# A change to a kernel

A Trainium2 kernel in raw Bass. Each change is traced through the code before it is run; then its result is given, and at the end why.

## The kernel

This version passes the check below.

~~~python
from contextlib import ExitStack
import concourse.bass as bass
from concourse import mybir
F32 = mybir.dt.float32
F32R = mybir.dt.float32r
I32 = mybir.dt.int32
ALU = mybir.AluOpType
ACT = mybir.ActivationFunctionType
P = 128
DMA = 16
LOOKED_UP = 7
TILES_PER_TURN = 4
ROW_SLOTS = 2
GROUP = 4
QUADS = 4
ONEHOT_SLOTS = 4
def features_by_way(table_rows):
    by_size = sorted(range(len(table_rows)), key=lambda f: (table_rows[f], f))
    looked_up = sorted(by_size[:LOOKED_UP])
    return [f for f in range(len(table_rows)) if f not in looked_up], looked_up
def dlrm_tower(nc, x_t, ids, ids_looked, gathered, looked, w1, b1, w2, b2, w3, y_out):
    B = ids.shape[0]
    D = x_t.shape[0]
    NGATHER, NLOOK = len(gathered), len(looked)
    F = NGATHER + NLOOK
    NF = F + 1
    H1, H2 = w1.shape[1], w2.shape[1]
    N1, N2 = H1 // P, H2 // P
    TILES = B // P
    TURNS = TILES // TILES_PER_TURN
    TURN = TILES_PER_TURN * P
    HALF = 2 * P
    GROUPS = [list(range(f, min(f + GROUP, NGATHER))) for f in range(0, NGATHER, GROUP)]
    NG = len(GROUPS)
    BANK_SAMPLES = P // 2
    ROUNDS = BANK_SAMPLES // QUADS
    TABLE_P = 125
    CHUNKS = looked[0][1].shape[0] // TABLE_P
    ONEHOTS = NLOOK * CHUNKS
    assert D == P and TILES_PER_TURN == 4 and TILES % TILES_PER_TURN == 0 and NG % 2 == 1
    assert ROUNDS * F * 4 <= 2048 and CHUNKS % ONEHOT_SLOTS == 0
    assert all(table.shape[0] == TABLE_P * CHUNKS for _, table in looked)
    pair_row = [sum(F - r for r in range(i)) for i in range(F)]
    PAIRS = F * NF // 2
    k_rows = [min(P, PAIRS - k) for k in range(0, PAIRS, P)]
    KZ = len(k_rows)
    z_moves = []
    for i in range(F):
        at, j, end = pair_row[i], i, F
        while j < end:
            n = min(end - j, P - at % P)
            z_moves.append((i, j, n, at // P, at % P))
            at, j = at + n, j + n
    with ExitStack() as ctx:
        def sb(name, shape, dt=F32):
            return ctx.enter_context(nc.sbuf_tensor(name, shape, dt))
        def psum(name, shape):
            return ctx.enter_context(nc.psum_tensor(name, shape, F32))
        def sem(name):
            return ctx.enter_context(nc.semaphore(name))
        identity = sb("identity", [P, P])
        x_sb = sb("x_sb", [P, 2, HALF])
        idx_all = sb("idx_all", [P, TILES, F], I32)
        idx = sb("idx", [P, ROW_SLOTS, F], I32)
        rows = sb("rows", [P, ROW_SLOTS, NGATHER, D])
        emb = sb("emb", [P, TILES_PER_TURN, P, NF])
        dots = sb("dots", [P, F * HALF])
        h1 = sb("h1", [P, N1 * HALF])
        dots_ijs = dots[0:F, :].rearrange("i (j s) -> i j s", s=HALF)
        h1_nb = h1[:, :].rearrange("p (n b) -> p n b", b=HALF)
        z = sb("z", [P, KZ, HALF])
        w1_sb = sb("w1_sb", [P, KZ + 1, H1])
        w2_sb = sb("w2_sb", [P, N1, H2])
        w3_sb = sb("w3_sb", [P, N2])
        b1_sb = sb("b1_sb", [P, N1])
        b2_sb = sb("b2_sb", [P, N2])
        h2 = sb("h2", [P, N2, HALF])
        y_sb = sb("y_sb", [1, HALF])
        table_hi = sb("table_hi", [TABLE_P, NLOOK, CHUNKS * D], F32R)
        table_lo = sb("table_lo", [TABLE_P, NLOOK, CHUNKS * D], F32R)
        ids_sb = sb("ids_sb", [P, NLOOK, TURN], I32)
        row_of = sb("row_of", [P, CHUNKS])
        onehot = sb("onehot", [TABLE_P, ONEHOT_SLOTS, TURN], F32R)
        fit = F * HALF // (CHUNKS * D)
        raw = [(dots, k) if k < fit else (h1, k - fit) for k in range(NLOOK)]
        raw = [where[0:TABLE_P, k * CHUNKS * D:(k + 1) * CHUNKS * D] for where, k in raw]
        turned = [psum(f"turned{i}", [P, 512]) for i in range(2)]
        dot_ps = [psum(f"dot_ps{i}", [P, 512]) for i in range(2)]
        looked_ps = psum("looked_ps", [P, TURN])
        h1_ps = psum("h1_ps", [P, N1, HALF])
        h2_ps = psum("h2_ps", [P, N2, HALF])
        y_ps = h1_ps[0:1, 0, :]
        weights_in = sem("weights_in")
        x_in = [sem("x_in_even"), sem("x_in_odd")]
        identity_zero = sem("identity_zero")
        identity_ready = sem("identity_ready")
        row_of_ready = sem("row_of_ready")
        idx_in = sem("idx_in")
        idx_ready = sem("idx_ready")
        rows_in = [[sem(f"rows_in{v}_{g}") for g in range(NG)] for v in range(ROW_SLOTS)]
        table_in = [sem(f"table_in{k}") for k in range(NLOOK)]
        hi_ready = sem("hi_ready")
        lo_ready = sem("lo_ready")
        ids_in = sem("ids_in")
        onehot_ready = sem("onehot_ready")
        onehot_used = sem("onehot_used")
        looked_taken = sem("looked_taken")
        pool_steps = sem("pool_steps")
        sp_steps = sem("sp_steps")
        turned_full = sem("turned_full")
        emb_act = sem("emb_act")
        emb_dve = sem("emb_dve")
        emb_x = sem("emb_x")
        dots_full = [sem(f"dots_full{k}") for k in range(2)]
        dots_act = sem("dots_act")
        dots_dve = sem("dots_dve")
        z_in = sem("z_in")
        h1_full = sem("h1_full")
        h1_ready = sem("h1_ready")
        h2_full = sem("h2_full")
        h2_ready = sem("h2_ready")
        y_full = sem("y_full")
        y_ready = sem("y_ready")
        y_stored = [sem("y_stored_even"), sem("y_stored_odd")]
        def count(value):
            return not isinstance(value, int) or value > 0
        def tiles_before(turn, u):
            return turn * TILES_PER_TURN + u
        def halves_before(turn, u):
            return turn * (TILES_PER_TURN // 2) + u // 2
        def groups_before(turn, u, g):
            return turn * (TILES_PER_TURN * NG) + (u * NG + g)
        def even_groups_before(turn, u, g):
            return turn * (TILES_PER_TURN * NG // 2) + (u * NG + g + 1) // 2
        def odd_groups_before(turn, u, g):
            return turn * (TILES_PER_TURN * NG // 2) + (u * NG + g) // 2
        def is_even(u, g):
            return (u * NG + g) % 2 == 0
        block = ctx.enter_context(nc.Block())
        @block.sync
        def _(sp):
            def load_ids(turn):
                if count(turn):
                    sp.wait_ge(onehot_ready, turn * ONEHOTS)
                    sp.sem_inc(sp_steps, 1)
                sp.dma_start(ids_sb[:, :, :], ids_looked[:, bass.ds(turn * TURN, TURN)].partition_broadcast(P)) \
                    .then_inc(ids_in, DMA)
            def load_x(half, parity, wait=True):
                if wait:
                    sp.wait_ge(h1_full, (half - 1) * N1)
                    sp.sem_inc(sp_steps, 1)
                sp.dma_start(x_sb[:, parity, :], x_t[:, bass.ds(half * HALF, HALF)]).then_inc(x_in[parity], DMA)
            def move_pairs(half):
                sp.wait_ge(dots_act, half * 2 + 2)
                sp.wait_ge(dots_dve, half * 2 + 2)
                sp.sem_inc(sp_steps, 1)
                if count(half):
                    sp.wait_ge(h1_full, half * N1)
                for i, j, n, chunk, row in z_moves:
                    sp.dma_start(z[row:row + n, chunk, :], dots_ijs[i:i + 1, j:j + n, :]).then_inc(z_in, DMA)
            def store_y(half, parity):
                sp.wait_ge(y_ready, half + 1)
                sp.sem_inc(sp_steps, 1)
                sp.dma_start(y_out[:, bass.ds(half * HALF, HALF)], y_sb[:, :]).then_inc(y_stored[parity], DMA)
            sp.dma_start(idx_all[:, :, :], ids.rearrange("(t p) f -> p t f", p=P)).then_inc(idx_in, DMA)
            load_ids(0)
            load_x(0, 0, wait=False)
            load_x(1, 1, wait=False)
            for c, k in enumerate(k_rows):
                sp.dma_start(w1_sb[0:k, c, :], w1[c * P:c * P + k, :]).then_inc(weights_in, DMA)
            sp.dma_start(w1_sb[:, KZ, :], w1[PAIRS:PAIRS + D, :]).then_inc(weights_in, DMA)
            sp.dma_start(w2_sb[:, :, :], w2.rearrange("(c p) n -> p c n", p=P)).then_inc(weights_in, DMA)
            sp.dma_start(w3_sb[:, :], w3).then_inc(weights_in, DMA)
            sp.dma_start(b1_sb[:, :], b1).then_inc(weights_in, DMA)
            sp.dma_start(b2_sb[:, :], b2).then_inc(weights_in, DMA)
            move_pairs(0)
            with sp.Fori(1, TURNS) as turn:
                load_ids(turn)
                load_x(turn * 2, 0)
                store_y(turn * 2 - 2, 0)
                move_pairs(turn * 2 - 1)
                load_x(turn * 2 + 1, 1)
                store_y(turn * 2 - 1, 1)
                move_pairs(turn * 2)
            store_y(TURNS * 2 - 2, 0)
            move_pairs(TURNS * 2 - 1)
            store_y(TURNS * 2 - 1, 1)
            sp.wait_ge(y_stored[0], DMA * TURNS)
            sp.wait_ge(y_stored[1], DMA * TURNS)
        WEIGHTS = DMA * (KZ + 1 + 4)
        @block.gpsimd
        def _(pool):
            pool.memset(identity[:, :], 0.0).then_inc(identity_zero, 1)
            pool.wait_ge(identity_zero, 1)
            pool.affine_select(out=identity[:, :], in_=identity[:, :], compare_op=ALU.not_equal, fill=1.0,
                               base=0, pattern=[[-1, P]], channel_multiplier=1).then_inc(identity_ready, 1)
            pool.iota(row_of[:, :], pattern=[[1, CHUNKS]], base=0, channel_multiplier=CHUNKS,
                      allow_small_or_imprecise_dtypes=True).then_inc(row_of_ready, 1)
            def gather(turn, u):
                v = u % ROW_SLOTS
                if count(groups_before(turn, u - ROW_SLOTS, NG)):
                    pool.wait_ge(turned_full, groups_before(turn, u - ROW_SLOTS, NG))
                    pool.sem_inc(pool_steps, 1)
                pool.tensor_copy(idx[:, v, :], idx_all[:, tiles_before(turn, u), :]).then_inc(idx_ready, 1)
                pool.wait_ge(idx_ready, tiles_before(turn, u) + 1)
                pool.sem_inc(pool_steps, 1)
                for g, group in enumerate(GROUPS):
                    for n in group:
                        feature, table = gathered[n]
                        pool.indirect_dma_start(
                            out=rows[:, v, n, :], out_offset=None, in_=table,
                            in_offset=bass.IndirectOffsetOnAxis(ap=idx[:, v, feature:feature + 1], axis=0),
                        ).then_inc(rows_in[v][g], DMA)
            pool.wait_ge(idx_in, DMA)
            for u in range(TILES_PER_TURN):
                gather(0, u)
            with pool.Fori(1, TURNS) as turn:
                for u in range(TILES_PER_TURN):
                    gather(turn, u)
        @block.tensor
        def _(pe):
            def look_up(turn):
                for k in range(NLOOK):
                    if count(turn * NLOOK + k):
                        pe.wait_ge(looked_taken, turn * NLOOK + k)
                    if isinstance(turn, int):
                        pe.wait_ge(hi_ready, k + 1)
                        pe.wait_ge(lo_ready, k + 1)
                    for c in range(CHUNKS):
                        slot = onehot[:, c % ONEHOT_SLOTS, :]
                        pe.wait_ge(onehot_ready, turn * ONEHOTS + (k * CHUNKS + c + 1))
                        pe.matmul(looked_ps[:, :], table_hi[:, k, c * D:(c + 1) * D], slot,
                                  start=c == 0, stop=False)
                        last = pe.matmul(looked_ps[:, :], table_lo[:, k, c * D:(c + 1) * D], slot,
                                         start=False, stop=c == CHUNKS - 1)
                        last.then_inc(onehot_used, 1)
            def transpose_tile(turn, u):
                v = u % ROW_SLOTS
                for g, group in enumerate(GROUPS):
                    pe.wait_ge(rows_in[v][g], halves_before(turn, u) * (DMA * len(group)) + DMA * len(group))
                    if is_even(u, g):
                        bank, taken, before = turned[0], emb_act, even_groups_before(turn, u, g)
                    else:
                        bank, taken, before = turned[1], emb_dve, odd_groups_before(turn, u, g)
                    if count(before):
                        pe.wait_ge(taken, before)
                    for n, f in enumerate(group):
                        last = pe.transpose(bank[:, n * P:(n + 1) * P], rows[:, v, f, :], identity[:, :])
                    last.then_inc(turned_full, 1)
            def dot_tile(turn, u):
                if u == 0:
                    pe.wait_ge(looked_taken, turn * NLOOK + NLOOK)
                pe.wait_ge(emb_act, even_groups_before(turn, u, NG))
                pe.wait_ge(emb_dve, odd_groups_before(turn, u, NG))
                pe.wait_ge(emb_x, tiles_before(turn, u) + 1)
                for k, taken in enumerate((dots_act, dots_dve)):
                    before = tiles_before(turn, u)
                    if count(before):
                        pe.wait_ge(taken, before)
                    for r in range(ROUNDS):
                        for a in range(QUADS):
                            s = k * BANK_SAMPLES + r * QUADS + a
                            last = pe.matmul(dot_ps[k][32 * a:32 * a + F, r * F:(r + 1) * F],
                                             emb[:, u, s, 0:F], emb[:, u, s, 1:NF], start=True, stop=True)
                    last.then_inc(dots_full[k], 1)
            def mlp(half, parity):
                pe.wait_ge(z_in, half * (DMA * len(z_moves)) + DMA * len(z_moves))
                for n in range(N1):
                    for c, k in enumerate(k_rows):
                        pe.matmul(h1_ps[:, n, :], w1_sb[0:k, c, n * P:(n + 1) * P], z[0:k, c, :],
                                  start=c == 0, stop=False)
                    pe.matmul(h1_ps[:, n, :], w1_sb[:, KZ, n * P:(n + 1) * P], x_sb[:, parity, :],
                              start=False, stop=True).then_inc(h1_full, 1)
                for n in range(N2):
                    for c in range(N1):
                        if n == 0:
                            pe.wait_ge(h1_ready, half * N1 + c + 1)
                        last = pe.matmul(h2_ps[:, n, :], w2_sb[:, c, n * P:(n + 1) * P], h1_nb[:, c, :],
                                         start=c == 0, stop=c == N1 - 1)
                    last.then_inc(h2_full, 1)
                for c in range(N2):
                    pe.wait_ge(h2_ready, half * N2 + c + 1)
                    last = pe.matmul(y_ps, w3_sb[:, c:c + 1], h2[:, c, :], start=c == 0, stop=c == N2 - 1)
                last.then_inc(y_full, 1)
            pe.wait_ge(identity_ready, 1)
            look_up(0)
            for u in range(TILES_PER_TURN):
                transpose_tile(0, u)
                dot_tile(0, u)
                if u == 0:
                    pe.wait_ge(weights_in, WEIGHTS)
                if u == 2:
                    mlp(0, 0)
            with pe.Fori(1, TURNS) as turn:
                look_up(turn)
                for u in range(TILES_PER_TURN):
                    transpose_tile(turn, u)
                    dot_tile(turn, u)
                    if u == 0:
                        mlp(turn * 2 - 1, 1)
                    if u == 2:
                        mlp(turn * 2, 0)
            mlp(TURNS * 2 - 1, 1)
        def copy_group(eng, copy, turn, u, g, done):
            eng.wait_ge(turned_full, groups_before(turn, u, g) + 1)
            if g < 2:
                if count(turn):
                    eng.wait_ge(dots_full[1], tiles_before(turn - 1, u) + 1)
            group = GROUPS[g]
            source = turned[0 if is_even(u, g) else 1][:, 0:len(group) * P].rearrange("d (f s) -> d f s", s=P)
            target = emb[:, u, :, group[0]:group[-1] + 1].rearrange("d s f -> d f s")
            copy(target, source).then_inc(done, 1)
        def copy_dots(eng, copy, turn, u, k, done):
            eng.wait_ge(dots_full[k], tiles_before(turn, u) + 1)
            half = halves_before(turn, u)
            if u % 2 == 0 and count(half):
                eng.wait_ge(z_in, half * (DMA * len(z_moves)))
            first = (u % 2) * P + k * BANK_SAMPLES
            for a in range(QUADS):
                source = dot_ps[k][32 * a:32 * a + F, 0:ROUNDS * F].rearrange("i (r j) -> i j r", j=F)
                target = dots_ijs[:, :, first + a:first + BANK_SAMPLES:QUADS]
                last = copy(target, source)
            last.then_inc(done, 1)
        @block.scalar
        def _(act):
            def copy(target, source):
                return act.activation(target, source, ACT.Copy)
            def take_looked_up(turn):
                for k in range(NLOOK):
                    act.wait_ge(onehot_used, turn * ONEHOTS + (k + 1) * CHUNKS)
                    if k == 0 and count(turn):
                        act.wait_ge(dots_full[1], tiles_before(turn, 0))
                    source = looked_ps[:, :].rearrange("d (u s) -> d u s", s=P)
                    copy(emb[:, :, :, NGATHER + k], source).then_inc(looked_taken, 1)
            def tile(turn, u):
                for g in range(NG):
                    if is_even(u, g):
                        copy_group(act, copy, turn, u, g, emb_act)
                copy_dots(act, copy, turn, u, 0, dots_act)
            def mlp(turn, parity):
                half = turn * 2 + parity
                for n in range(N1):
                    act.wait_ge(h1_full, half * N1 + (n // 2 * 2 + 2))
                    act.activation(h1_nb[:, n, :], h1_ps[:, n, :], ACT.Relu,
                                   bias=b1_sb[:, n:n + 1]).then_inc(h1_ready, 1)
                for n in range(N2):
                    act.wait_ge(h2_full, half * N2 + (n // 2 * 2 + 2))
                    act.activation(h2[:, n, :], h2_ps[:, n, :], ACT.Relu,
                                   bias=b2_sb[:, n:n + 1]).then_inc(h2_ready, 1)
                act.wait_ge(y_full, half + 1)
                if count(turn + parity):
                    act.wait_ge(y_stored[1 - parity], (turn + parity) * DMA)
                act.activation(y_sb[:, :], y_ps, ACT.Copy).then_inc(y_ready, 1)
            for k, (_, table) in enumerate(looked):
                act.dma_start(raw[k], table.rearrange("(p c) d -> p (c d)", c=CHUNKS)).then_inc(table_in[k], DMA)
            for k in range(NLOOK):
                act.wait_ge(table_in[k], DMA)
                copy(table_hi[:, k, :], raw[k]).then_inc(hi_ready, 1)
            take_looked_up(0)
            for u in range(TILES_PER_TURN):
                tile(0, u)
                if u == 0:
                    act.wait_ge(weights_in, WEIGHTS)
                if u == 2:
                    mlp(0, 0)
            with act.Fori(1, TURNS) as turn:
                take_looked_up(turn)
                for u in range(TILES_PER_TURN):
                    tile(turn, u)
                    if u == 0:
                        mlp(turn - 1, 1)
                    if u == 2:
                        mlp(turn, 0)
            mlp(TURNS - 1, 1)
        @block.vector
        def _(dve):
            def copy(target, source):
                return dve.tensor_copy(target, source)
            def make_onehots(turn):
                dve.wait_ge(ids_in, turn * DMA + DMA)
                for n in range(ONEHOTS):
                    k, c = divmod(n, CHUNKS)
                    if isinstance(turn, int) and c == 0:
                        dve.wait_ge(hi_ready, k + 1)
                        dve.tensor_tensor(table_lo[:, k, :], raw[k], table_hi[:, k, :].bitcast(F32),
                                          ALU.subtract).then_inc(lo_ready, 1)
                    if count(turn * ONEHOTS + (n + 1 - ONEHOT_SLOTS)):
                        dve.wait_ge(onehot_used, turn * ONEHOTS + (n + 1 - ONEHOT_SLOTS))
                    dve.tensor_scalar(onehot[:, c % ONEHOT_SLOTS, :], ids_sb[0:TABLE_P, k, :],
                                      row_of[0:TABLE_P, c:c + 1], None, ALU.is_equal).then_inc(onehot_ready, 1)
            def tile(turn, u):
                dve.wait_ge(x_in[u // 2], turn * DMA + DMA)
                if count(turn):
                    dve.wait_ge(dots_full[1], tiles_before(turn - 1, u) + 1)
                copy(emb[:, u, :, F], x_sb[:, u // 2, (u % 2) * P:(u % 2 + 1) * P]).then_inc(emb_x, 1)
                for g in range(NG):
                    if not is_even(u, g):
                        copy_group(dve, copy, turn, u, g, emb_dve)
                copy_dots(dve, copy, turn, u, 1, dots_dve)
            dve.wait_ge(row_of_ready, 1)
            make_onehots(0)
            for u in range(TILES_PER_TURN):
                tile(0, u)
            with dve.Fori(1, TURNS) as turn:
                make_onehots(turn)
                for u in range(TILES_PER_TURN):
                    tile(turn, u)
def kernel(**inputs):
    import numpy as np
    import concourse.bacc as bacc
    from concourse.bass_utils import run_bass_kernel_spmd
    ids = np.asarray(inputs["ids"])
    n_samples, n_tables = ids.shape
    names = [f"tbl_{f}" for f in range(n_tables)]
    arrays = {name: np.ascontiguousarray(inputs[name]) for name in names + ["ids", "W_top2"]}
    gathered, looked_up = features_by_way([arrays[name].shape[0] for name in names])
    order = gathered + looked_up + [n_tables]
    row = {pair: n for n, pair in enumerate(zip(*np.triu_indices(n_tables + 1, k=1)))}
    pairs = [row[min(a, b), max(a, b)] for i, a in enumerate(order) for b in order[i + 1:]]
    w1 = np.asarray(inputs["W_top1"])
    arrays["w1"] = np.ascontiguousarray(w1[np.array(pairs + list(range(len(pairs), w1.shape[0])))])
    arrays["ids_looked"] = np.ascontiguousarray(ids.T[np.array(looked_up)])
    arrays["x_t"] = np.ascontiguousarray(np.asarray(inputs["r_dense_x"]).T)
    arrays["b1"] = np.ascontiguousarray(np.asarray(inputs["b_top1"]).reshape(-1, P).T)
    arrays["b2"] = np.ascontiguousarray(np.asarray(inputs["b_top2"]).reshape(-1, P).T)
    arrays["w3"] = np.ascontiguousarray(np.asarray(inputs["W_top3"]).reshape(-1, P).T)
    arrays = {f"in_{name}": a for name, a in arrays.items()}
    nc = bacc.Bacc("TRN2", target_bir_lowering=False, num_devices=1)
    d = {name: nc.dram_tensor(name, a.shape, mybir.dt.from_np(a.dtype), kind="ExternalInput").ap()
         for name, a in arrays.items()}
    y = nc.dram_tensor("y", (1, n_samples), F32, kind="ExternalOutput").ap()
    dlrm_tower(nc, d["in_x_t"], d["in_ids"], d["in_ids_looked"], [(f, d[f"in_tbl_{f}"]) for f in gathered],
               [(f, d[f"in_tbl_{f}"]) for f in looked_up], d["in_w1"], d["in_b1"], d["in_W_top2"], d["in_b2"],
               d["in_w3"], y)
    r = run_bass_kernel_spmd(nc, [arrays], core_ids=[0])
    return np.asarray(r.results[0]["y"]).reshape(n_samples, 1)
~~~

## The check

Each version is built for the chip and then run in the instruction-level simulator with its race detector on. The run must end, and the outputs must be finite and agree with the reference within bounds. A version can fail by a data race, a semaphore race, a deadlock, NaN or inf, wrong values, a read of memory that it has not written, or a refusal by the build. The simulator fills memory that was never written with NaN and refuses most reads of bytes that still belong to an earlier tile.

## Change 1, to the kernel above

~~~diff
--- before.py
+++ after.py
@@ -8,7 +8,7 @@
 ACT = mybir.ActivationFunctionType
 P = 128
 DMA = 16
-LOOKED_UP = 7
+LOOKED_UP = 6
 TILES_PER_TURN = 4
 ROW_SLOTS = 2
 GROUP = 4
@@ -18,6 +18,28 @@
     by_size = sorted(range(len(table_rows)), key=lambda f: (table_rows[f], f))
     looked_up = sorted(by_size[:LOOKED_UP])
     return [f for f in range(len(table_rows)) if f not in looked_up], looked_up
+def pair_blocks(features, chunk_rows):
+    shapes = []
+    def cover(first, n):
+        if n <= 4:
+            shapes.append((first, n - 1, first + 1, n - 1))
+            return
+        a = n // 2
+        for j in range(0, n - a, chunk_rows // a):
+            shapes.append((first, a, first + a + j, min(chunk_rows // a, n - a - j)))
+        cover(first, a)
+        cover(first + a, n - a)
+    cover(0, features)
+    shapes.sort(key=lambda b: -b[1] * b[3])
+    used, blocks = [], []
+    for i, n, j, m in shapes:
+        fits = [c for c in range(len(used)) if used[c] + n * m <= chunk_rows]
+        if not fits:
+            fits = [len(used)]
+            used.append(0)
+        blocks.append((i, n, j, m, fits[0], used[fits[0]]))
+        used[fits[0]] += n * m
+    return blocks, used
 def dlrm_tower(nc, x_t, ids, ids_looked, gathered, looked, w1, b1, w2, b2, w3, y_out):
     B = ids.shape[0]
     D = x_t.shape[0]
@@ -40,17 +62,9 @@
     assert D == P and TILES_PER_TURN == 4 and TILES % TILES_PER_TURN == 0 and NG % 2 == 1
     assert ROUNDS * F * 4 <= 2048 and CHUNKS % ONEHOT_SLOTS == 0
     assert all(table.shape[0] == TABLE_P * CHUNKS for _, table in looked)
-    pair_row = [sum(F - r for r in range(i)) for i in range(F)]
-    PAIRS = F * NF // 2
-    k_rows = [min(P, PAIRS - k) for k in range(0, PAIRS, P)]
+    z_moves, k_rows = pair_blocks(NF, P)
     KZ = len(k_rows)
-    z_moves = []
-    for i in range(F):
-        at, j, end = pair_row[i], i, F
-        while j < end:
-            n = min(end - j, P - at % P)
-            z_moves.append((i, j, n, at // P, at % P))
-            at, j = at + n, j + n
+    MOVED = DMA * len(z_moves)
     with ExitStack() as ctx:
         def sb(name, shape, dt=F32):
             return ctx.enter_context(nc.sbuf_tensor(name, shape, dt))
@@ -66,7 +80,7 @@
         emb = sb("emb", [P, TILES_PER_TURN, P, NF])
         dots = sb("dots", [P, F * HALF])
         h1 = sb("h1", [P, N1 * HALF])
-        dots_ijs = dots[0:F, :].rearrange("i (j s) -> i j s", s=HALF)
+        dots_ijs = [dots[first:first + F, :].rearrange("i (j s) -> i j s", s=HALF) for first in (0, 32)]
         h1_nb = h1[:, :].rearrange("p (n b) -> p n b", b=HALF)
         z = sb("z", [P, KZ, HALF])
         w1_sb = sb("w1_sb", [P, KZ + 1, H1])
@@ -150,14 +164,15 @@
                     sp.wait_ge(h1_full, (half - 1) * N1)
                     sp.sem_inc(sp_steps, 1)
                 sp.dma_start(x_sb[:, parity, :], x_t[:, bass.ds(half * HALF, HALF)]).then_inc(x_in[parity], DMA)
-            def move_pairs(half):
+            def move_pairs(half, parity):
                 sp.wait_ge(dots_act, half * 2 + 2)
                 sp.wait_ge(dots_dve, half * 2 + 2)
                 sp.sem_inc(sp_steps, 1)
                 if count(half):
                     sp.wait_ge(h1_full, half * N1)
-                for i, j, n, chunk, row in z_moves:
-                    sp.dma_start(z[row:row + n, chunk, :], dots_ijs[i:i + 1, j:j + n, :]).then_inc(z_in, DMA)
+                for i, n, j, m, chunk, row in z_moves:
+                    sp.dma_start(z[row:row + n * m, chunk, :], dots_ijs[parity][i:i + n, j - 1:j - 1 + m, :]) \
+                        .then_inc(z_in, DMA)
             def store_y(half, parity):
                 sp.wait_ge(y_ready, half + 1)
                 sp.sem_inc(sp_steps, 1)
@@ -168,22 +183,22 @@
             load_x(1, 1, wait=False)
             for c, k in enumerate(k_rows):
                 sp.dma_start(w1_sb[0:k, c, :], w1[c * P:c * P + k, :]).then_inc(weights_in, DMA)
-            sp.dma_start(w1_sb[:, KZ, :], w1[PAIRS:PAIRS + D, :]).then_inc(weights_in, DMA)
+            sp.dma_start(w1_sb[:, KZ, :], w1[KZ * P:KZ * P + D, :]).then_inc(weights_in, DMA)
             sp.dma_start(w2_sb[:, :, :], w2.rearrange("(c p) n -> p c n", p=P)).then_inc(weights_in, DMA)
             sp.dma_start(w3_sb[:, :], w3).then_inc(weights_in, DMA)
             sp.dma_start(b1_sb[:, :], b1).then_inc(weights_in, DMA)
             sp.dma_start(b2_sb[:, :], b2).then_inc(weights_in, DMA)
-            move_pairs(0)
+            move_pairs(0, 0)
             with sp.Fori(1, TURNS) as turn:
                 load_ids(turn)
                 load_x(turn * 2, 0)
+                move_pairs(turn * 2 - 1, 1)
                 store_y(turn * 2 - 2, 0)
-                move_pairs(turn * 2 - 1)
                 load_x(turn * 2 + 1, 1)
+                move_pairs(turn * 2, 0)
                 store_y(turn * 2 - 1, 1)
-                move_pairs(turn * 2)
+            move_pairs(TURNS * 2 - 1, 1)
             store_y(TURNS * 2 - 2, 0)
-            move_pairs(TURNS * 2 - 1)
             store_y(TURNS * 2 - 1, 1)
             sp.wait_ge(y_stored[0], DMA * TURNS)
             sp.wait_ge(y_stored[1], DMA * TURNS)
@@ -264,7 +279,7 @@
                                              emb[:, u, s, 0:F], emb[:, u, s, 1:NF], start=True, stop=True)
                     last.then_inc(dots_full[k], 1)
             def mlp(half, parity):
-                pe.wait_ge(z_in, half * (DMA * len(z_moves)) + DMA * len(z_moves))
+                pe.wait_ge(z_in, half * MOVED + MOVED)
                 for n in range(N1):
                     for c, k in enumerate(k_rows):
                         pe.matmul(h1_ps[:, n, :], w1_sb[0:k, c, n * P:(n + 1) * P], z[0:k, c, :],
@@ -287,19 +302,17 @@
             for u in range(TILES_PER_TURN):
                 transpose_tile(0, u)
                 dot_tile(0, u)
-                if u == 0:
-                    pe.wait_ge(weights_in, WEIGHTS)
-                if u == 2:
-                    mlp(0, 0)
+            pe.wait_ge(weights_in, WEIGHTS)
+            mlp(0, 0)
             with pe.Fori(1, TURNS) as turn:
                 look_up(turn)
                 for u in range(TILES_PER_TURN):
                     transpose_tile(turn, u)
                     dot_tile(turn, u)
-                    if u == 0:
+                    if u == 1:
                         mlp(turn * 2 - 1, 1)
-                    if u == 2:
-                        mlp(turn * 2, 0)
+                mlp(turn * 2, 0)
+            pe.wait_ge(y_ready, TURNS * 2 - 1)
             mlp(TURNS * 2 - 1, 1)
         def copy_group(eng, copy, turn, u, g, done):
             eng.wait_ge(turned_full, groups_before(turn, u, g) + 1)
@@ -313,12 +326,12 @@
         def copy_dots(eng, copy, turn, u, k, done):
             eng.wait_ge(dots_full[k], tiles_before(turn, u) + 1)
             half = halves_before(turn, u)
-            if u % 2 == 0 and count(half):
-                eng.wait_ge(z_in, half * (DMA * len(z_moves)))
+            if u % 2 == 0 and count(half - 1):
+                eng.wait_ge(z_in, (half - 1) * MOVED)
             first = (u % 2) * P + k * BANK_SAMPLES
             for a in range(QUADS):
                 source = dot_ps[k][32 * a:32 * a + F, 0:ROUNDS * F].rearrange("i (r j) -> i j r", j=F)
-                target = dots_ijs[:, :, first + a:first + BANK_SAMPLES:QUADS]
+                target = dots_ijs[u // 2][:, :, first + a:first + BANK_SAMPLES:QUADS]
                 last = copy(target, source)
             last.then_inc(done, 1)
         @block.scalar
@@ -359,18 +372,15 @@
             take_looked_up(0)
             for u in range(TILES_PER_TURN):
                 tile(0, u)
-                if u == 0:
-                    act.wait_ge(weights_in, WEIGHTS)
-                if u == 2:
-                    mlp(0, 0)
+            act.wait_ge(weights_in, WEIGHTS)
+            mlp(0, 0)
             with act.Fori(1, TURNS) as turn:
                 take_looked_up(turn)
                 for u in range(TILES_PER_TURN):
                     tile(turn, u)
-                    if u == 0:
+                    if u == 1:
                         mlp(turn - 1, 1)
-                    if u == 2:
-                        mlp(turn, 0)
+                mlp(turn, 0)
             mlp(TURNS - 1, 1)
         @block.vector
         def _(dve):
@@ -416,9 +426,17 @@
     gathered, looked_up = features_by_way([arrays[name].shape[0] for name in names])
     order = gathered + looked_up + [n_tables]
     row = {pair: n for n, pair in enumerate(zip(*np.triu_indices(n_tables + 1, k=1)))}
-    pairs = [row[min(a, b), max(a, b)] for i, a in enumerate(order) for b in order[i + 1:]]
-    w1 = np.asarray(inputs["W_top1"])
-    arrays["w1"] = np.ascontiguousarray(w1[np.array(pairs + list(range(len(pairs), w1.shape[0])))])
+    blocks, used = pair_blocks(n_tables + 1, P)
+    w_top1 = np.asarray(inputs["W_top1"])
+    w1 = np.zeros(((len(used) + 1) * P, w_top1.shape[1]), w_top1.dtype)
+    for i, n, j, m, chunk, first in blocks:
+        for a in range(n):
+            for b in range(m):
+                if i + a < j + b:
+                    pair = order[i + a], order[j + b]
+                    w1[chunk * P + first + a * m + b] = w_top1[row[min(pair), max(pair)]]
+    w1[len(used) * P:] = w_top1[len(row):]
+    arrays["w1"] = w1
     arrays["ids_looked"] = np.ascontiguousarray(ids.T[np.array(looked_up)])
     arrays["x_t"] = np.ascontiguousarray(np.asarray(inputs["r_dense_x"]).T)
     arrays["b1"] = np.ascontiguousarray(np.asarray(inputs["b_top1"]).reshape(-1, P).T)
~~~

### Trace

1. Hunks in order.
- `LOOKED_UP` 7 to 6: NGATHER, NLOOK, GROUPS, `rows`, `table_hi`/`table_lo`, `raw`.
- `pair_blocks`: new block cover of the pair triangle, packed into chunks.
- `z_moves, k_rows`, `MOVED`: new move list, KZ, `z_in` counts.
- `dots_ijs`: two views, partitions 0.. and 32.. of `dots`.
- `move_pairs(half, parity)`: 3-D source, `n * m` target rows.
- x weights read from `w1[KZ * P:...]`.
- SP order: moves before stores.
- PE and ACT: mlp(0) after all four tiles; in the loop after u == 1 and at turn end; new `pe.wait_ge(y_ready, TURNS * 2 - 1)`.
- `copy_dots`: waits one half less, target by `u // 2`.
- Host: w1 rebuilt with zero rows.

2. Sizes. The table count is not printed. `ROUNDS * F * 4 <= 2048` gives F <= 32; an F of 26 fits the code (NGATHER 19, NG 5 odd). It is used below as the likely number. New: NGATHER 20, five groups of 4, NG 5, still odd. CHUNKS 8 and N1 4 are likewise likely. `fit` = 26*256 // 1024 = 6, so all six raw tables lie in `dots`, none in `h1`. SBUF: `rows` grows 1 KiB per partition, each of the two tables shrinks 4 KiB. Net smaller.

3. Does `pair_blocks(27, 128)` cover each pair once? cover(0,27): a = 13, step 9: (0,13,13,9), (0,13,22,5). cover(0,13): (0,6,6,7). cover(13,14): (13,7,20,7). cover(0,6): (0,3,3,3), then (0,2,1,2), (3,2,4,2). cover(6,7): (6,3,9,4), (6,2,7,2), (9,3,10,3). cover(13,7): (13,3,16,4), (13,2,14,2), (16,3,17,3). cover(20,7): (20,3,23,4), (20,2,21,2), (23,3,24,3). Areas 117, 65, 42, 49, four 9s, three 12s, five 4s: 365. Leaves waste 3 each for three n = 4 leaves and 1 each for five n = 3 leaves, 14; 365 - 14 = 351 = 27*26/2. Exact.

4. Packing by size: 117 to chunk 0; 65 and 49 to chunk 1 (114); 42 to chunk 2; 12 to chunk 1 (126); 12, 12 to chunk 2 (66); 9 to chunk 0 (126); 9, 9, 9 to chunk 2 (93); five 4s to chunk 2 (113). `k_rows` = [126, 126, 113], KZ 3, no row gaps. `z[0:k, c, :]` therefore reads only moved rows, and `w1_sb[0:k, c, :]` only loaded ones. WEIGHTS counts KZ + 1 + 4 = 8 loads; eight are issued.

5. Values. PE writes rows i from `emb[..., 0:F]`, columns from `1:NF`, so column j-1 holds feature j. The move reads `i:i + n, j - 1:j - 1 + m`. Largest row 25, largest column 26-1 = 25: inside F. Block (0,2,1,2) includes (1,1), a dot product that is computed and finite, met by a zero row since `i + a < j + b` is false. The host writes row `first + a * m + b`; element order of the source [n, m, 256] onto [n*m, 256] is the same. `w1` has 512 rows, `w1[384:512]` is the 128 x rows from `w_top1[len(row):]`. The values agree.

6. Is the move legal? Source dim 0 steps partitions, j steps 256 elements inside the partition, as the Trainium skill's DMA rules ask of an SBUF side. The shapes differ: [13, 9, 256] against [117, 256]. The old line had [1, n, 256] against [n, 256], so rank equality is not demanded, but a comparison after dropping ones would now differ. The Trainium skill does not say what the builder compares. This remains as residual risk. The engine count by its divisor rule is 13 for that block, and completion still adds 16.

7. Engine writes at partitions 32 to 57: start 32, 26 rows, one quadrant; one tensor input from PSUM. Legal for ACT and DVE.

8. Raw tables lie in `dots[0:125]`, which covers both views. ACT's first write follows `dots_full[0]`, after PE `look_up(0)` waited `lo_ready` up to 6; DVE's reads are therefore over. DVE writes after `hi_ready` 6. Closed.

9. Reuse of dots. Turn 1, u = 0: half 2, waits `z_in` >= 1*MOVED: move 0, last reader of view 0. u = 2: half 3, waits 2*MOVED: move 1, last reader of view 1. Turn 0, u = 2: half - 1 = 0, no wait, first use of view 1. Middle turn t: 2t-1 and 2t moves, the same relation. Can increments of the next move fill the count? Move h waits `h1_full` h*N1, given after mlp(h-1) waited `z_in` at h*MOVED, so the earlier set is complete. MOVED = 256.

10. SP walk. Prologue move 0 needs dots 2. Turn 1: load_ids (onehots of turn 0); load_x(2,0) needs `h1_full` N1, from mlp(0); move 1 needs dots 4 and `h1_full` N1; store 0 needs `y_ready` 1; load_x(3,1) needs 2*N1, from mlp(1), which PE runs after u = 1; move 2 needs dots 6; store 1 needs `y_ready` 2. DVE tile(1,2) waits for x half 3, and mlp(1) needs only tiles 0 and 1 of turn 1 plus move 1. No cycle. Act's y copy in mlp(1) needs store 0, already issuable; in mlp(2) it needs store 1, whose predecessors need dots 6 and `h1_full` 2*N1. Fine. Last: move 2T-1 needs dots 4T and `h1_full` (2T-1)*N1 from mlp(2T-2); store 2T-2 needs its y; PE then takes mlp(2T-1). It ends.

11. x_sb overwrite: load_x(2t,0) follows mlp(2t-2), whose z rests on `dots_dve` of tiles u = 0, 1, after DVE's x copies. The odd half is alike with u = 2, 3. Both readers are done.

12. `y_ps` shares the bank of `h1_ps[:, 0:2]`. What puts ACT's y read before the next mlp on PE? After mlp(2t-1): dot_tile(t,2) waits `emb_act` counts that ACT gives after its mlp. After mlp(2t): PE's next dot_tile waits `looked_taken`, given after ACT's mlp(t,0). After mlp(2T-2) no tile comes before mlp(2T-1); `pe.wait_ge(y_ready, TURNS * 2 - 1)` covers precisely that. The wait is met by ACT with no dependence on the final mlp.

13. Other buffers. `h1` and `h2` writes by ACT follow the next mlp's `h1_full`/`h2_full`, and matmuls complete in order. `h1_ps` reads precede h2 matmuls through `h1_ready`. Weights waits stand before mlp(0) on both engines. `y_sb` reuse is held by `y_stored[1 - parity]`.

14. Gathers: `rows_in` targets use len(group) = 4, with slot reuse behind `turned_full`. The extra table goes through `gathered`, and `emb` column NGATHER + k reaches 25, then x at 26. All columns are written.

15. Weighing: no race, cycle or value fault was found. The riskiest new access is the halved-back dots reuse, closed by `eng.wait_ge(z_in, (half - 1) * MOVED)` together with the `h1_full` wait in `move_pairs`; next is the bank reuse closed by the `y_ready` wait. What stays open is the shape pair of step 6. The forecast is a pass.

Verdict before the run: it passes the check (chance of passing: 85 in 100).

### Result

The version passed the check.

## Why change 1 passed

A near version failed with a data race:

~~~text
PsumBankConflict: PSUM bank conflict (core 0): PE WRITE(h1_ps) and the earlier Activation READ(h1_ps) both use PSUM bank 5, partitions 0-31, and nothing orders them: the earlier instruction is Activation instruction #189 and engine PE is only synchronized with Activation instructions through #188.
Prior Instruction I-3019 : ACT Activation wait:S[y_stored_odd]>=R[Activation_tmp_2946] out=[dt.float32@y_sb_set:[[256, 1], [1, 256]]] in=[dt.float32@h1_ps_set:[[1024, 1], [1, 256]], 0, 1, 0] func=ActivationFunctionType.Copy  update:S[y_ready]++1
[cut]
~~~

From that version to this one:

~~~diff
--- before.py
+++ after.py
@@ -192,9 +192,9 @@
             with sp.Fori(1, TURNS) as turn:
                 load_ids(turn)
+                load_x(turn * 2, 0)
                 move_pairs(turn * 2 - 1, 1)
-                load_x(turn * 2, 0)
                 store_y(turn * 2 - 2, 0)
+                load_x(turn * 2 + 1, 1)
                 move_pairs(turn * 2, 0)
-                load_x(turn * 2 + 1, 1)
                 store_y(turn * 2 - 1, 1)
             move_pairs(TURNS * 2 - 1, 1)
@@ -313,4 +313,5 @@
                         mlp(turn * 2 - 1, 1)
                 mlp(turn * 2, 0)
+            pe.wait_ge(y_ready, TURNS * 2 - 1)
             mlp(TURNS * 2 - 1, 1)
         def copy_group(eng, copy, turn, u, g, done):
~~~

The tightest place is PSUM bank 5. `y_ps = h1_ps[0:1, 0, :]` lies in the bank that holds `h1_ps[:, 0, :]` and `h1_ps[:, 1, :]`, so ACT's copy of y must end before PE's next `mlp` writes there.

Elsewhere other waits on PE give that order. After `mlp(turn * 2 - 1, 1)`, `dot_tile` of u = 2 waits for `emb_act` counts that ACT reaches only after its copy. After `mlp(turn * 2, 0)` inside the loop, the next turn waits on `looked_taken`. After the last trip, `mlp(TURNS * 2 - 1, 1)` follows with no tile between. Its `z_in` wait concerns SP's moves, not ACT's copy of y.

The near version lacked `pe.wait_ge(y_ready, TURNS * 2 - 1)`. Its message gives a PE write of `h1_ps` against ACT instruction #189, a Copy from `h1_ps` into `y_sb` that updates `y_ready`, with PE synchronized only through #188. The wait on `y_stored_odd` marks a parity-0 half. #188 is likely the last Relu, known to PE through `h2_ready`; the PE write is likely the first of the final `mlp`.

The rule is the message's and also the PSUM page's: two engines on one bank and quadrant need an order. On the chip an overlap raises `PSUM_COLLISION` and can give wrong data (not run).

The trace in hindsight. The forecast was right. Step 12 decided it: it finds the shared bank, names the wait that orders each pair of consecutive `mlp` calls, and shows that only the last pair needs `pe.wait_ge(y_ready, TURNS * 2 - 1)`. The recount for 27 features gives 16 blocks, area 365, 351 pairs, chunks of 126, 126 and 113 rows, and `MOVED` 256. Step 2 takes F = 26, 8 chunks and N1 = 4 as likely, since the inputs are not printed; the packing numbers rest on F = 26 alone, and the row pitch of 1024 for `h1_ps` in the message bears out N1 = 4. The open doubt of step 6, a three-dimensional source against a two-dimensional target, is settled for the builder and simulator by the pass, not for the chip.

To carry over. When phases are moved so that two calls sharing a PSUM bank become adjacent in an epilogue, check which wait orders the reader's last access before the writer's next one, since inside the loop the work between them may have supplied it.
